# A change to a kernel

A Trainium2 kernel in raw Bass. Each change is traced through the code before it is run; then its result is given, and at the end why.

## The inputs

From the reference program:

~~~python
kernel_name = 'mk_conv_seq_d2_conv_nchw32_r4_f5168c'
~~~

The reference program's inputs, by name, type and shape:

~~~text
x: float32 [16, 32, 32, 32]
L0_conv_w1: float32 [32, 32, 3, 3]
L0_conv_b1: float32 [32]
L0_conv_w2: float32 [32, 64, 3, 3]
L0_conv_b2: float32 [32]
L0_conv_w3: float32 [32, 96, 3, 3]
L0_conv_b3: float32 [32]
L0_conv_w4: float32 [32, 128, 3, 3]
L0_conv_b4: float32 [32]
L0_conv_w5: float32 [32, 160, 3, 3]
L0_conv_b5: float32 [32]
L0_conv_w6: float32 [32, 160, 3, 3]
L0_conv_b6: float32 [32]
L0_conv_H: float32 [32, 32]
L1_conv_w1: float32 [192, 32, 1, 1]
L1_conv_w2: float32 [192, 1, 3, 3]
L1_conv_w3: float32 [32, 192, 1, 1]
~~~

## The kernel

This version passes the check below. Parts that the changes do not touch are left out, as marked.

~~~python
import numpy as np
import concourse.bass as bass
from concourse import mybir
from contextlib import ExitStack
F32 = mybir.dt.float32
F32R = mybir.dt.float32r
F16 = mybir.dt.float16
BF16 = mybir.dt.bfloat16
ALU = mybir.AluOpType
ACT = mybir.ActivationFunctionType
AX = mybir.AxisListType
B, C, S = 16, 32, 32
PX = S * S
NP = 128
PAIRS = B // 2
BATCH = 4
NB = B // BATCH
PLANES = 192
NG = PLANES // C
# ... lines 20 to 22 left out
MAGIC = 12582912.0
IN_BF16 = MAGIC + 0x4340
ZERO = 192.0
HALF = 512
GRANT = 4
MADE = 12
ROWS = 8
RUN = 2 * S
# ... lines 31 to 35 left out
PH = S // 2
FS = PH + 1
FIELD = FS * FS
CUT = 386
SLOT = 3 * CUT
# ... lines 41 to 45 left out
MIX = 9 * C
# ... lines 47 to 50 left out
def by_rows(pixels):
    return pixels.rearrange("p (a l b) -> p a b l", l=S, b=2)
# ... lines 53 to 58 left out
def dense_block(nc, block, semaphore, x_res, x_pads, x_mix, w_conv, bias, w_mix, h_cols, h_rows, b6, w_int, ident_in, keep):
    with ExitStack() as ctx:
        def sb(name, shape, dt=F32):
            return ctx.enter_context(nc.sbuf_tensor(name, shape, dt))
        sem = semaphore
# ... lines 64 to 69 left out
        hc = sb("hc", [NP, 3, S])
        hr = sb("hr", [96, S])
        bias_sb = sb("bias_sb", [NP, 4])
        b6_sb = sb("b6_sb", [NP, 1])
        ident, ones = keep.ident, keep.ones
        w2_sum = sb("w2_sum", [NP, NG])
        stat, top, top_d, inv = sb("stat", [NP, 3]), sb("top", [3, 1]), sb("top_d", [3, 3]), sb("inv", [NP, 3])
        x_own = [[sb(f"x_own{p}{u}", [NP, ROWS, RUN]) for u in range(2)] for p in range(2)]
        D = [[sb(f"D{f}{u}", [NP, 2, ROWS, RUN], F32R) for u in range(2)] for f in range(4)]
        r = [sb(f"r{u}", [64, 8, 2, S]) for u in range(2)]
        part = [sb(f"part{u}", [64, 8, 2, S]) for u in range(2)]
        F = [sb(f"F{u}", [NP, 2, HALF]) for u in range(2)]
        F_hl = [sb(f"F_hl{u}", [NP, 2, 2, HALF], F32R) for u in range(2)]
        X4 = [sb(f"X4{u}", [96, 2, HALF], F32R) for u in range(2)]
        Y = sb("Y", [NP, 2, 8, MIX])
        mix_raw = Y[:, 0, 0:2]
        Zt = sb("Zt", [96, 2, PX])
        St = sb("St", [NP, 2, PX // 4])
        xb = [sb(f"xb{p}", [NP, 2, PX // 4]) for p in range(2)]
        sums_ps = ctx.enter_context(nc.psum_tensor("sums_ps", [NP, 4, HALF], F32))
        mix_ps = ctx.enter_context(nc.psum_tensor("mix_ps", [NP, 4, HALF], F32))
# ... lines 91 to 110 left out
        s1_begun, s1_done, zt_done = sem("s1_begun"), sem("s1_done"), sem("zt_done")
        s3_done, st_done, sum_done = sem("s3_done"), sem("st_done"), sem("sum_done")
        xb_in = [sem(f"xb_in{p}") for p in range(2)]
        mx_done = keep.mx_done
        int_in, id_in, stat_ready, stat_turned = sem("int_in"), sem("id_in"), sem("stat_ready"), sem("stat_turned")
# ... lines 116 to 128 left out
        def conv_sums(s, u):
            return (mix_ps if is_first(s) else sums_ps)[:, 2 * u:2 * u + 2]
        def own_sum(s, u, f):
            return conv_sums(s, u)[64:NP, (f - 1) // 2, :]
        def side_sums(s, u, f):
            if f == 4:
                return conv_sums(s, u)[:, 0, :]
            return sums_ps[:, 2 * u + 1, :] if is_first(s) else mix_ps[:, u, :]
        def banks(p, u):
            return sums_ps if not u and is_before_last(p) else mix_ps
# ... lines 139 to 144 left out
        def is_last(s):
            return isinstance(s, int) and s == PAIRS
        def is_before_last(s):
            return isinstance(s, int) and s == PAIRS - 1
        def mixed(p, u):
            at = 0 if is_before_last(p) else PX // 4 * u
            return banks(p, u)[0:96, :, at:at + PX // 4] if is_before_last(p) else mix_ps[0:96, :, at:at + PX // 4]
        def no_next(s):
            return isinstance(s, int) and s >= PAIRS - 1
        @block.sync
        def _(sp):
# ... lines 156 to 187 left out
            sp.dma_start(hr[:], h_rows).then_inc(h_in, 16)
            sp.dma_start(mix_raw.rearrange("p k m -> p (k m)"), w_mix).then_inc(mix_in, 16)
            sp.dma_start(b6_sb[:], b6).then_inc(c_in, 16)
            sp.dma_start(ident[:], ident_in).then_inc(id_in, 16)
            def step(s, odd, batch):
# ... lines 193 to 225 left out
                sp.wait_ge(mx_done, p + GRANT)
# ... lines 227 to 229 left out
        def _(pool):
# ... lines 231 to 234 left out
            nc.gpsimd.memset(keep.c2_most[:], 0.0).then_inc(keep.made, 1)
            pool.wait_ge(w_quantised, 1)
            w_q = keep.w_q
            for g in range(NG):
                pool.wait_ge(own_ready[1], (2 + g // 3) * 3 + 1)
                values = w_q[:, W3:WX].rearrange("p (g t) -> p g t", t=16)[:, g, :]
                nc.gpsimd.tensor_tensor(
                    out=keep.diag[:, g], in0=keep.blocks[:].unsqueeze(1).broadcast_to([NP, 16, C]),
                    in1=values.unsqueeze(2).broadcast_to([NP, 16, C]), op=ALU.mult).then_inc(keep.made, 1)
            w3 = w_q[:, W1:W3].rearrange("p (g m) -> p g m", m=NP)
            pool.wait_ge(own_ready[1], 4 * 3 + 1)
            for half in (0, 64):
                nc.gpsimd.tensor_copy(keep.w3_swap[:, :, half:half + 64], w3[:, :, 64 - half:NP - half])\
                    .then_inc(keep.made, 1)
        @block.scalar
        def _(act):
# ... lines 251 to 289 left out
            def high_4(s, u):
# ... lines 291 to 293 left out
                for h in range(2):
                    k = slice(32 * h, 32 * h + 32)
                    last = nc.scalar.activation(X4[u][k, h], part[u][k].rearrange("p a b l -> p (a b l)"), ACT.Relu)
                last.then_inc(x4_hi[u], 1)
            def copy_4(u):
                for h in range(2):
                    k = slice(32 * h, 32 * h + 32)
                    last = nc.scalar.activation(X4[u][64:96, h], part[u][k].rearrange("p a b l -> p (a b l)"),
                                                ACT.Relu)
                last.then_inc(x4_copied[u], 1)
            def take_mix(p, u, groups=range(8)):
                n = p * 2 + u
                act.wait_ge(s1_done, p + GRANT)
                for g in groups:
                    act.wait_ge(y_done, n * 8 + g + 1)
                    nc.scalar.activation(Y[:, u, g], banks(p, u)[:, g % 4, 0:MIX], ACT.Copy).then_inc(y_out, 1)
# ... lines 310 to 331 left out
            def step(s, odd, batch):
# ... lines 333 to 369 left out
                if not is_before_last(s):
                    copy_4(1)
            steps(act, step)
            act.wait_ge(sum_done, 2 * PAIRS - 2)
            for q in range(4):
                nc.scalar.activation(fields_phase(keep, NB - 1, 0, q), values_phase(keep, NB - 1, 0, q), ACT.Copy)
            act.wait_ge(sum_done, 2 * PAIRS)
            for q in range(4):
                last = nc.scalar.activation(fields_phase(keep, NB - 1, 2, q), values_phase(keep, NB - 1, 2, q),
                                            ACT.Copy)
            last.then_inc(keep.last_fields, 1)
        @block.vector
        def _(dve):
            for free in (zt_done, st_done, mx_done):
                dve.sem_inc(free, GRANT)
# ... lines 385 to 392 left out
            def split_2(s, u):
                dve.wait_ge(high2_done[u], s + 1)
                for b in range(2):
                    last = nc.vector.scalar_tensor_tensor(
                        out=own(2, u, 1)[:, :, b, :], in0=part[u][:, :, b, :], scalar=0.0,
                        in1=own(2, u, 0)[:, :, b, :].bitcast(F32), op0=ALU.max, op1=ALU.subtract)
                last.then_inc(own_ready[u], 1)
# ... lines 400 to 421 left out
            def low_4(s, u):
                dve.wait_ge(x4_hi[u], s + 1)
                for h in range(2):
                    k, low = slice(32 * h, 32 * h + 32), slice(32 - 32 * h, 64 - 32 * h)
                    last = nc.vector.scalar_tensor_tensor(
                        out=X4[u][low, h], in0=part[u][k].rearrange("p a b l -> p (a b l)"), scalar=0.0,
                        in1=X4[u][k, h].bitcast(F32), op0=ALU.max, op1=ALU.subtract)
                last.then_inc(x4_lo[u], 1)
            def turn_s1(p, u):
                n = p * 2 + u
                dve.wait_ge(s1_done, p + (1 + GRANT + (u if is_before_last(p) else 0)))
                dve.wait_ge(s3_done, n + (GRANT - 1))
# ... lines 434 to 444 stand in the diff
                    dve.wait_ge(c_in, 32)
                    dve.wait_ge(xb_in[pair], (batch + 1) * 16)
                dve.wait_ge(st_done, p * 2 + u + (1 + GRANT))
                st = St[:, u].rearrange("p (l pi i) -> p pi l i", l=PH // 2, pi=2)
                xt = xb[pair][:, u].rearrange("p (l pi i) -> p pi l i", l=PH // 2, pi=2)
                for pi in range(2):
                    for a in range(2):
                        k = slice(64 * a, 64 * a + 64)
                        last = nc.vector.scalar_tensor_tensor(
                            out=keep.values[64 * pi:64 * pi + 64, batch, m, PH // 2 * a:PH // 2 * (a + 1), :],
                            in0=st[k, pi], scalar=b6_sb[k], in1=xt[k, pi], op0=ALU.add, op1=ALU.add)
                last.then_inc(sum_done, 1)
            def largest(p, odd, batch):
                dve.wait_ge(sum_done, p * 2 + 2)
                m = 2 * (1 - odd)
                nc.vector.tensor_reduce(keep.mx[:, bass.ts(p, 1)], keep.values[:, batch, m:m + 2],
                                        AX.XYZ, ALU.max, apply_absolute_value=True).then_inc(mx_done, 1)
            def largest_last(u):
                dve.wait_ge(sum_done, 2 * PAIRS - 1 + u)
                nc.vector.tensor_reduce(keep.mx[:, PAIRS - 1 + u:PAIRS + u], keep.values[:, NB - 1, 2 + u],
                                        AX.XY, ALU.max, apply_absolute_value=True).then_inc(mx_done, 1)
# ... lines 466 to 470 left out
            def link(ins):
                done[0] += 1
                ins.then_inc(chain, 1)
                dve.wait_ge(chain, done[0])
            def weight_peaks():
                w = w_raw[:].rearrange("p n m -> p (n m)")
                dve.wait_ge(int_in, 16)
                nc.vector.tensor_reduce(stat[:, 0:1], w[:, 0:W1], AX.X, ALU.max, apply_absolute_value=True)
                nc.vector.tensor_reduce(stat[:, 1:2], w[:, WX:W2], AX.X, ALU.max, apply_absolute_value=True)
                nc.vector.tensor_reduce(stat[:, 2:3], w[:, W1:W3], AX.X, ALU.max, apply_absolute_value=True)\
                    .then_inc(stat_ready, 1)
            def top_weights():
                dve.wait_ge(stat_turned, 1)
                dve.wait_ge(id_in, 16)
                link(nc.vector.tensor_reduce(top[:], sums_ps[0:3, 1, 0:NP], AX.X, ALU.max))
                nc.vector.tensor_scalar(top_d[:], ident[0:3, 0:3], top[:], None, ALU.mult).then_inc(top_ready, 1)
            def weight_scales():
                dve.wait_ge(spread, 1)
                link(nc.vector.tensor_scalar(keep.w_scale[:], sums_ps[:, 3, HALF - 3:HALF], 1.0 / QMAX, SMALL,
# ... lines 490 to 492 left out
            def quantise_weights():
                w = w_raw[:].rearrange("p n m -> p (n m)")
                for n, (a, b) in enumerate(((0, W1), (W3, W2), (W1, W3))):
                    last = nc.vector.tensor_scalar(w[:, a:b], w[:, a:b], inv[:, n:n + 1], MAGIC,
                                                   ALU.mult, ALU.add)
                link(last)
                link(nc.vector.tensor_scalar(keep.w_q[:], w[:, 0:W2], MAGIC, None, ALU.subtract))
            def sum_weights():
                w_q = keep.w_q
                link(nc.vector.tensor_reduce(w2_sum[:], w_q[:, WX:W2].rearrange("p (g t) -> p g t", t=9),
                                             AX.X, ALU.add))
                nc.vector.tensor_scalar(keep.w2_bias[:], w2_sum[:], -ZERO, None, ALU.mult)
                with nc.allow_low_precision("sums of at most 42, exact in bfloat16"):
                    nc.vector.tensor_reduce(keep.w3_sum[:], w_q[:, W1:W3].rearrange("p (g m) -> p m g", m=NP),
                                            AX.X, ALU.add)
                for q in range(4):
                    last = nc.vector.tensor_copy(keep.blocks[32 * q:32 * q + 32],
                                                 ident[32 * q:32 * q + 32, 32 * q:32 * q + 32])
                last.then_inc(w_quantised, 1)
# ... lines 512 to 516 left out
            def low_w(n):
                dve.wait_ge(w_hi, n + 1)
                cols = slice(64 if n in ALONE else 0, NP)
# ... lines 520 to 538 left out
            def step(s, odd, batch):
                p = s - 1
                before = 1 - odd, batch - odd
                if is_last(s):
                    turn_s1(p - 1, 1)
                    turn_back(p - 1, 0)
                    turn_back(p - 1, 1)
                    add_up(p - 1, 0, *before)
                    turn_s1(p, 0)
                    add_up(p - 1, 1, *before)
# ... lines 549 to 556 stand in the diff
                    return
                if is_first(s):
                    dve.wait_ge(zeroed, 2)
                if not is_second(s):
                    split(s, 1, 0)
                    if has_finish(s):
                        turn_s1(p - 1, 1)
                    split(s, 1, 1)
# ... lines 565 to 615 left out
                else:
                    turn_s1(p, 0)
# ... lines 618 to 620 left out
        def _(pe):
            pe.sem_inc(s3_done, GRANT)
            pe.sem_inc(s1_done, GRANT)
            def conv(s, u, f, n, bank, start):
                for d in TAPS:
                    for h, (wp, xp) in enumerate(((0, 0), (0, 1), (1, 0))):
                        last = nc.tensor.matmul(tap_out(conv_sums(s, u)[:, bank, :], d), w_hl[:, wp, n, d, :],
                                                tap_in(D[f][u][:, xp], d), start=start and d == 1 and h == 0,
                                                stop=d == 2 and h == 2, skip_group_check=True)
                return last
# ... lines 631 to 633 left out
            def turn_peaks():
                pe.wait_ge(id_in, 16)
                pe.wait_ge(stat_ready, 1)
                pe.wait_ge(added[0], 1)
                nc.tensor.transpose(sums_ps[0:3, 1, 0:NP], stat[:], ident[:]).then_inc(stat_turned, 1)
            def spread_weights():
                pe.wait_ge(top_ready, 1)
                pe.wait_ge(added[1], 1)
                nc.tensor.matmul(sums_ps[:, 3, HALF - 3:HALF], ones[0:3, :], top_d[:], start=True, stop=True)\
# ... lines 643 to 652 left out
            def conv0_first(u):
                for n, (w, x) in enumerate(((0, 0), (1, 0), (0, 1))):
# ... lines 655 to 661 left out
                    for d in TAPS:
                        last = nc.tensor.matmul(tap_out(conv_sums(0, u)[:, 0, :], d), w_hl[:, w, 0, d, :],
                                                tap_in(D[0][u][:, x], d), start=n == 0 and d == 1,
                                                stop=n == 2 and d == 2, skip_group_check=True)
                last.then_inc(conv0_done[u], 1)
# ... lines 667 to 669 left out
            def conv_alone(s, u, f, n):
                weights(s, n + 1)
                for d in TAPS:
                    for w, x in ((0, 1), (1, 0)):
                        last = nc.tensor.matmul(tap_out(side_sums(s, u, f), d), w_hl[:, w, n, d, :],
                                                tap_in(D[f - 1][u][:, x], d), start=d == 1 and w == 0,
                                                stop=d == 2 and w == 1, skip_group_check=True)
                last.then_inc(conv_done[u], 1)
# ... lines 678 to 692 left out
            def mix_ready(p, u):
                pe.wait_ge(f_lo[u], p + 1)
                if banks(p, u) is not sums_ps:
                    for done in (zt_done, st_done) if u else (zt_done,):
                        pe.wait_ge(done, p * 2 + GRANT)
# ... lines 698 to 700 left out
            def mix_rows(p, u, g):
                h, k = g // 4, slice(NP * (g % 4), NP * (g % 4) + NP)
                if g >= 4:
                    pe.wait_ge(y_out, (p * 2 + u) * 8 + (g - 3))
                elif banks(p, u) is sums_ps and g % 2 == 0:
                    pe.wait_ge(added[g // 2], 2 * PAIRS)
                y = banks(p, u)[:, g % 4, 0:MIX]
                for n, (wp, xp) in enumerate(((0, 0), (0, 1), (1, 0))):
                    nc.tensor.matmul(y, F_hl[u][:, xp, h, k], mix_hl[:, wp],
                                     start=n == 0, stop=False, skip_group_check=True)
            def mix_x4(p, u, g):
                nc.tensor.matmul(banks(p, u)[:, g % 4, 0:MIX], X4[u][:, g // 4, NP * (g % 4):NP * (g % 4) + NP],
                                 mix4_hl[:], start=False, stop=True, skip_group_check=True).then_inc(y_done, 1)
# ... lines 714 to 723 left out
            def stage1(p, *us):
                pe.wait_ge(y_out, p * 16 + 8 * (us[-1] + 1))
                pe.sem_inc(s1_begun, 1)
                out = banks(p, us[0])
                for d in range(3):
                    for j in range(4):
                        k = slice(32 * j, 32 * j + 32)
                        for dy in range(3):
                            at = 96 * d + 32 * dy
                            y = Y[k, us[0]:us[-1] + 1, :, at:at + 32].rearrange("k u g o -> k (u g) o")
                            last = nc.tensor.matmul(out[32 * dy:32 * dy + 32, j, 0:PX // 4 * len(us)], hc[k, d], y,
                                                    start=d == 0, stop=d == 2, skip_group_check=True)
                last.then_inc(s1_done, 1)
            def stage3(p, u):
                pe.wait_ge(zt_done, p * 2 + (u + 1 + GRANT))
                zt = Zt[:, u, :].rearrange("p (o q l) -> p q o l", q=4, o=C)
                for q in range(4):
# ... lines 741 to 746 stand in the diff
                                     skip_group_check=True)
            def step(s, odd, batch):
                p = s - 1
                dct = not is_first(s)
                if is_last(s):
                    mix_ready(p, 0)
                    for g in range(4):
# ... lines 754 to 760 left out
                    pe.wait_ge(zt_done, p * 2 + GRANT)
                    for u in range(2):
                        stage3(p - 1, u)
                    stage1(p, 0)
                    mix_ready(p, 1)
                    mix_x4_ready(p, 1)
                    for g in range(4):
                        mix_rows(p, 1, g)
                        mix_x4(p, 1, g)
                    stage3(p, 0)
                    for g in range(4, 8):
                        mix_rows(p, 1, g)
                        mix_x4(p, 1, g)
# ... lines 774 to 781 stand in the diff
                    pe.wait_ge(sum_done, p * 2 + 2)
                    idle(1)
                    return
                if is_first(s):
                    conv0_first(0)
                    conv0_first(1)
                    conv0_on(0, 0)
                    conv0_on(0, 1)
# ... lines 790 to 809 left out
                if has_finish(s):
                    pe.wait_ge(y_out, p * 16 + 8)
                    stage3(p - 1, 0)
                    stage3(p - 1, 1)
# ... lines 814 to 827 left out
            for _ in range(8):
                nc.tensor.matmul(mix_ps[:, 3, 0:NP], ones[:], ones[:], start=True, stop=True)
            steps(pe, step)
def quantised_block(nc, block, semaphore, out, keep):
    w_q, fields, ident, ones = keep.w_q, keep.fields, keep.ident, keep.ones
    minus_zero, zero_pt, c2_most, w3_swap, diag = (
        keep.minus_zero, keep.zero_pt, keep.c2_most, keep.w3_swap, keep.diag)
    with ExitStack() as ctx:
        def sb(name, shape, dt=F32):
            return ctx.enter_context(nc.sbuf_tensor("q_" + name, shape, dt))
        def sem(name):
            return semaphore("q_" + name)
        stat = sb("stat", [NP, 3])
        top = sb("top", [1, 3])
        sc = sb("sc", [NP, 3, 5])
        last_scale = sb("last_scale", [NP, 1])
        w1_bias = sb("w1_bias", [NP, NG])
        xq = sb("xq", [NP, NB, SLOT])
        x_low = xq[:].bitcast(BF16).rearrange("p b (n k) -> p (b n) k", k=2)[:, :, 0]
        I = sb("I", [NP, NG, NB, SLOT], F16)
        by_tile = I[:].rearrange("p g b (k n) -> p (g b k n)", n=CUT).rearrange("p (t n) -> p t n", n=2 * CUT)
# ... lines 849 to 857 stand in the diff
        turned_ps, spread_ps = ps[:, 6], ps[:, 7]
        chain = sem("chain")
        stat_ready, turned, top_ready, spread = sem("stat_ready"), sem("turned"), sem("top_ready"), sem("spread")
        scale_ready, scaled, inverse = sem("scale_ready"), sem("scaled"), sem("inverse")
        xq_ready, xq_act = sem("xq_ready"), sem("xq_act")
        w1_summed, w1_bias_ready = sem("w1_summed"), sem("w1_bias_ready")
        c1_folded, c2_folded = sem("c1_folded"), sem("c2_folded")
        c2_last, c2_last_dve, c2_relu = sem("c2_last"), sem("c2_last_dve"), sem("c2_relu")
        c2_half = sem("c2_half")
        c1_done, c1_out, c1_out_dve = sem("c1_done"), sem("c1_out"), sem("c1_out_dve")
# ... lines 868 to 874 left out
        def _(sp):
            for b in range(NB):
                for n, (h, cols) in enumerate(c3_pieces(b)):
                    sp.wait_ge(c3_out, 2 * b + n + 1)
                    at = slice(HALF * h + cols.start, HALF * h + cols.stop)
# ... lines 880 to 884 left out
        def _(act):
            act.sem_inc(c2_out, GRANT)
# ... lines 887 to 900 left out
            with act.Fori(0, NG - 1) as g:
                for b in range(NB):
                    act.wait_ge(c2_done, g * NB + (b + 1))
                    nc.scalar.activation(I[:, g, b, 0:PX], ps[:, 2 * b:2 * b + 2].rearrange("p k n -> p (k n)"),
                                         ACT.Relu, bias=keep.w2_bias[:, bass.ts(g, 1)]).then_inc(c2_out, 1)
            for b in (0, 2):
                act.wait_ge(c2_done, (NG - 1) * NB + (b + 1))
                for h in range(2):
                    at = slice(HALF * h, HALF * h + HALF)
                    nc.scalar.activation(I[:, NG - 1, b, at], ps[:, 2 * b + h], ACT.Relu,
                                         bias=keep.w2_bias[:, NG - 1:NG]).then_inc(c2_last, 1)
                act.wait_ge(c2_last_dve, b // 2 + 1)
                nc.scalar.activation(I[:, NG - 1, b + 1, 0:PX], I[:, NG - 1, b + 1, 0:PX], ACT.Relu).then_inc(c2_relu, 1)
            act.wait_ge(c2_relu, 2)
            act.wait_ge(scale_ready, 3)
            for b in range(NB):
                mine = slice(5 if b == 0 else 4, NG)
                nc.scalar.activation(Iq[:, mine, b, 0:PX], I[:, mine, b, 0:PX], ACT.Identity, bias=zero_pt[:],
                                     scale=sc[:, 2, 3:4]).then_inc(q3_act, 1)
        @block.vector
        def _(dve):
            dve.sem_inc(c2_folded, GRANT)
            done = [0]
            def link(ins):
                done[0] += 1
                ins.then_inc(chain, 1)
                dve.wait_ge(chain, done[0])
            def rescale(n, between=None):
                v = sc[:, n]
                if n:
                    dve.wait_ge(scaled, n)
# ... lines 932 to 938 stand in the diff
                dve.wait_ge(spread, n + 1)
                if n:
                    link(nc.vector.tensor_scalar(v[:, 1:2], spread_ps[:, 0:1], v[:, 0:1], SMALL * QMAX,
                                                 ALU.mult, ALU.max))
                    nc.vector.reciprocal(v[:, 4:5], v[:, 1:2]).then_inc(inverse, 1)
                    nc.vector.tensor_scalar(v[:, 2:3], v[:, 1:2], 1.0 / QMAX, None, ALU.mult).then_inc(scaled, 1)
                    dve.wait_ge(inverse, n)
                    nc.vector.scalar_tensor_tensor(out=v[:, 3:4], in0=v[:, 4:5], scalar=QMAX, in1=v[:, 0:1],
                                                   op0=ALU.mult, op1=ALU.mult).then_inc(scale_ready, 1)
                else:
                    nc.vector.tensor_scalar(v[:, 2:3], spread_ps[:, 0:1], 1.0 / QMAX, SMALL,
                                            ALU.mult, ALU.max).then_inc(scaled, 1)
                    dve.wait_ge(scaled, 1)
                    nc.vector.reciprocal(v[:, 3:4], v[:, 2:3]).then_inc(scale_ready, 1)
                dve.wait_ge(scale_ready, n + 1)
            def keep_w1_bias():
# ... lines 955 to 962 stand in the diff
                                        ALU.mult, ALU.add).then_inc(xq_ready, 1)
            def fold_pair(i):
                dve.wait_ge(c1_out, 2 * i + 2)
                if i == 1:
                    nc.vector.tensor_tensor(out=c1_most[:], in0=c1_pair(by_tile, 0), in1=c1_pair(by_tile, 1),
                                            op=ALU.max).then_inc(c1_folded, 1)
                else:
                    dve.wait_ge(c1_folded, i - 1)
                    nc.vector.tensor_tensor(out=c1_most[:], in0=c1_most[:], in1=c1_pair(by_tile, i),
                                            op=ALU.max).then_inc(c1_folded, 1)
            since = 1
            for m, n in enumerate(C1_DVE):
                until = sum(pair[1] < n - 2 for pair in C1_PAIRS)
                for i in range(since, until):
                    fold_pair(i)
# ... lines 978 to 984 stand in the diff
                dve.wait_ge(c1_out, len(C1_ACT) - 1 + n)
                dve.wait_ge(c1_folded, len(C1_PAIRS) - 1)
                nc.vector.tensor_tensor(out=c1_most[:, n], in0=c1_most[:, n],
                                        in1=by_tile[:, C1_ACT[n - 2]], op=ALU.max).then_inc(c1_folded, 1)
# ... lines 989 to 998 stand in the diff
                for at, ready in ((slice(0, two), q2_first), (slice(two, SLOT), q2_ready)):
                    for b in range(2):
                        nc.vector.tensor_scalar(q2[:, 0, b, at], I[:, 0, b, at], sc[:, 1, 3:4], ZERO,
                                                ALU.mult, ALU.add).then_inc(ready, 1)
            def quantise(g, par, batches=range(NB)):
                for b in batches:
                    nc.vector.tensor_scalar(q2[:, par, b], I[:, g, b, :], sc[:, 1, 3:4], ZERO,
                                            ALU.mult, ALU.add).then_inc(q2_ready, 1)
            def peaks(g):
                for b in range(NB):
                    dve.wait_ge(c2_out, g * NB + (b + 1 + GRANT))
                    dve.wait_ge(c2_folded, g * NB + (b - 1 + GRANT))
                    most = c2_most[:, b % 2]
                    nc.vector.tensor_tensor(out=most, in0=most, in1=I[:, g, b, 0:PX],
                                            op=ALU.max).then_inc(c2_folded, 1)
            def last_peaks(g):
                for b in range(NB):
                    dve.wait_ge(c2_out, g * NB + (b + 1 + GRANT))
                    dve.wait_ge(c2_folded, g * NB + ((b - 1 if b < 2 else b) + GRANT))
                    most = c2_most[:, b % 2 if b < 2 else 0]
                    nc.vector.tensor_tensor(out=most, in0=most, in1=I[:, g, b, 0:PX],
                                            op=ALU.max).then_inc(c2_folded, 1)
                    if b == 1:
                        dve.wait_ge(c2_folded, g * NB + (2 + GRANT))
                        link(nc.vector.tensor_tensor(out=c2_most[:, 0], in0=c2_most[:, 0], in1=c2_most[:, 1],
                                                     op=ALU.max))
            def take_last(b):
# ... lines 1026 to 1032 stand in the diff
                link(nc.vector.tensor_tensor(out=c2_most[:, 0], in0=c2_most[:, 0], in1=I[:, NG - 1, 0, 0:PX],
                                             op=ALU.max))
                link(nc.vector.tensor_tensor(out=c2_most[:, 1, 0:HALF], in0=c2_most[:, 0, 0:HALF],
                                             in1=c2_most[:, 0, HALF:PX], op=ALU.max))
            def fold_third():
                most = c2_most[:, 1, 0:HALF]
                for h in range(2):
# ... lines 1040 to 1048 stand in the diff
            with dve.Fori(0, NG // 2 - 1) as k:
                for par in range(2):
                    peaks(k * 2 + par)
                    quantise(k * 2 + (par + 2), par)
            last_peaks(NG - 2)
            take_last(1)
            fold_first()
# ... lines 1056 to 1062 stand in the diff
                    if b >= 2:
                        dve.wait_ge(stored[b % 2][h], 16)
                    dve.wait_ge(c3_done, 2 * b + n + 1)
                    at = slice(HALF * h + cols.start, HALF * h + cols.stop)
                    nc.vector.scalar_tensor_tensor(
                        out=res[:, b % 2, at], in0=c3_home(ps, b, n), scalar=last_scale[:],
                        in1=keep.values[:, b].rearrange("p m l i -> p (m l i)")[:, at],
                        op0=ALU.mult, op1=ALU.add).then_inc(c3_out, 1)
            for b in range(NB):
                for mine in (slice(0, 2), slice(2, 5)) if b == 0 else (slice(0, 4),):
                    nc.vector.tensor_scalar(Iq[:, mine, b, 0:PX], I[:, mine, b, 0:PX], sc[:, 2, 3:4], ZERO,
                                            ALU.mult, ALU.add).then_inc(q3_ready, 1)
                if b == 0:
                    dve.wait_ge(scaled, 3)
                    nc.vector.tensor_tensor(out=last_scale[:], in0=sc[:, 2, 2:3], in1=keep.w_scale[:, 2:3],
                                            op=ALU.mult).then_inc(scale_read, 1)
                    dve.wait_ge(scale_read, 1)
                if b:
                    add_result(b - 1)
            add_result(NB - 1)
# ... lines 1083 to 1090 stand in the diff
                nc.tensor.matmul(spread_ps[:, 0:1], ones[0:1, :], top[0:1, n:n + 1],
                                 start=True, stop=True).then_inc(spread, 1)
            def keep_busy(count, bank=5):
                for _ in range(count):
                    nc.tensor.matmul(ps[:, bank], w_q[:, 0:NP], w_q[:, 0:HALF], start=True, stop=True)
            def sum_w1():
                for g in range(NG):
                    last = nc.tensor.matmul(ps[:, 5, g:g + 1], w_q[:, NP * g:NP * g + NP], minus_zero[:, 0:1],
                                            start=True, stop=True)
                last.then_inc(w1_summed, 1)
# ... lines 1101 to 1103 left out
            def offset(n):
                for h in range(2):
                    nc.tensor.matmul(c1_slot(ps, n)[:, h], w_q[:, NP * (n // 6):NP * (n // 6) + NP],
                                     minus_zero[:, 0:CUT], start=True, stop=False, skip_group_check=True)
            for n in C1_AHEAD:
                offset(n)
            for n in range(C1_TILES):
                if n >= 4:
                    mine, out_by = (C1_DVE, c1_out_dve) if n - 4 in C1_DVE else (C1_ACT, c1_out)
# ... lines 1113 to 1119 left out
                for h in range(2):
                    at = CUT * (2 * (n % 6) + h)
                    last = nc.tensor.matmul(c1_slot(ps, n)[:, h], w_q[:, NP * (n // 6):NP * (n // 6) + NP],
                                            x_low[:, at:at + CUT], start=n not in C1_OFFSET, stop=True,
                                            skip_group_check=True)
                last.then_inc(c1_done, 1)
            pe.wait_ge(c1_out_dve, len(C1_DVE))
            for last in range(2, -1, -1):
                pe.wait_ge(c1_out, len(C1_ACT) - last)
# ... lines 1129 to 1135 stand in the diff
            pe.wait_ge(inverse, 1)
            keep_busy(1)
            pe.wait_ge(scale_ready, 2)
            keep_busy(2)
            def c2_pair(g, two):
                par, sets = g % 2, (g * NB + two) // 2
                if g or two:
# ... lines 1143 to 1145 left out
                if g:
                    pe.wait_ge(c2_out, (g - 1) * NB + two + 2 + GRANT)
                for n, quarter in enumerate(zip(*(c2_tile(row, col) for row in range(2) for col in range(2)))):
# ... lines 1149 to 1152 left out
                    for row, col, b, h, pi, u, v, first, final in quarter:
                        rows = slice(64 * row, 64 * row + 64)
# ... lines 1155 to 1157 left out
                        last = nc.tensor.matmul(
# ... lines 1159 to 1161 left out
                            stop=final and row != b, skip_group_check=True)
                        if final and row == b:
                            last.then_inc(c2_half, 1)
                last.then_inc(c2_done, 2)
# ... lines 1166 to 1168 left out
            def zero_points(*banks):
                for bank in banks:
                    nc.tensor.matmul(ps[:, bank], keep.w3_sum[:], minus_zero[:], start=True, stop=False,
                                     skip_group_check=True)
            pe.wait_ge(c2_last, 2)
            pe.wait_ge(c2_last_dve, 1)
# ... lines 1175 to 1180 left out
            pe.wait_ge(c2_last_dve, 2)
            keep_busy(2, 4)
            pe.wait_ge(chain, C2_LINKS)
# ... lines 1184 to 1190 left out
            for b in range(NB):
# ... lines 1192 to 1194 left out
                for n, (h, cols) in enumerate(c3_pieces(b)):
                    bank = c3_home(ps, b, n)
                    if n == 2:
                        pe.wait_ge(c3_out, 1)
                        nc.tensor.matmul(bank, keep.w3_sum[:], minus_zero[:, cols], start=True, stop=False,
                                         skip_group_check=True)
                    for g in range(NG):
# ... lines 1202 to 1206 left out
                        last = nc.tensor.matmul(bank, w3,
                                                Iq[:, g, b, HALF * h + cols.start:HALF * h + cols.stop], start=False,
                                                stop=g == NG - 1, skip_group_check=True)
                    last.then_inc(c3_done, 1)
def c2_tile(row, col):
    for b, h in ((0, 0), (0, 1), (1, 0), (1, 1)) if row == 0 else ((1, 0), (1, 1), (0, 0), (0, 1)):
        pi = col ^ b
        taps = [(u, v) for u in range(2) for v in ((row,) if row == pi else (0, 1))]
        for n, (u, v) in enumerate(taps):
# ... lines 1216 to 1222 stand in the diff
C1_PAIRS = list(zip(C1_ACT[0:-2:2], C1_ACT[1:-2:2]))
C1_OFFSET = C1_DVE + [0, 1, 2, 5, 8, 10, 13, 15, 18, 21, 23, 26, 28, 31, 33, 35]
C1_AHEAD = [0, 1, 2]
def c3_pieces(b):
    whole = slice(0, HALF)
    return [(0, whole), (1, whole)] if b < NB - 1 else [(0, whole), (1, slice(0, HALF // 2)), (1, slice(HALF // 2, HALF))]
def c3_home(ps, b, n):
    return ps[:, 0, 0:HALF // 2] if n == 2 else ps[:, 2 * b + n, c3_pieces(b)[n][1]]
def c1_slot(ps, n):
    return ps[:, 2 * (n % 4):2 * (n % 4) + 2, 0:CUT]
# ... lines 1233 to 1236 left out
    return by_tile[:, a:b + 1:b - a]
class Kept:
    pass
def program(nc, x_res, x_pads, x_mix, w_conv, bias, w_mix, h_cols, h_rows, b6, w_int, ident, out):
    keep = Kept()
    with ExitStack() as ctx:
        def sb(name, shape, dt=F32):
# ... lines 1244 to 1250 stand in the diff
        keep.minus_zero, keep.zero_pt = sb("minus_zero", [NP, HALF], BF16), sb("zero_pt", [NP, 1])
        keep.c2_most = sb("c2_most", [NP, 2, PX], F16)
        keep.w3_swap = sb("w3_swap", [NP, NG, NP], BF16)
        keep.diag = sb("diag", [NP, NG, 16, C], BF16)
        keep.w2_bias = sb("w2_bias", [NP, NG])
        keep.w3_sum = sb("w3_sum", [NP, NP], BF16)
        keep.w_scale = sb("w_scale", [NP, 3])
        keep.w_q = sb("w_q", [NP, W2], BF16)
# ... lines 1259 to 1264 stand in the diff
def lay_out(a):
    f = {n: np.asarray(v) for n, v in a.items()}
    groups = ((0, (1, 2)), (0, (3, 4)), (1, (0, 2)), (1, (3, 4)), (2, (3, 4)), (3, (0, 4)))
    w_conv = np.zeros((4, C, len(groups), 3, 2, 2, C), np.float32)
    for n, (feature, convs) in enumerate(groups):
        for h, conv in enumerate(convs):
            if conv:
                w = f[f"L0_conv_w{conv}"][:, C * feature:C * feature + C]
# ... lines 1273 to 1276 left out
    x_pads = np.zeros((B, 4, C, ROWS, 2, S), np.float32)
    for q, u in enumerate((0, 2, -2, 4)):
        for a, b in np.ndindex(8, 2):
            if 0 <= 4 * a + b + u < S:
# ... lines 1281 to 1283 left out
    w6 = f["L0_conv_w6"].transpose(1, 3, 2, 0).reshape(5, C, MIX)
# ... lines 1285 to 1287 left out
    x_mix = f["x"].reshape(B, C, 8, 2, 2, S).transpose(0, 1, 3, 2, 4, 5)
    H = f["L0_conv_H"]
    order = np.arange(S).reshape(2, PH // 2, 2).transpose(0, 2, 1).reshape(S)
    h_cols = np.zeros((4, S, 3, S), np.float32)
    h_rows = np.zeros((3, S, S), np.float32)
    for d in range(3):
        lo, hi = max(0, 1 - d), min(S, S + 1 - d)
        h_rows[d, :, lo:hi] = H.T[:, lo + d - 1:hi + d - 1]
    h_cols[:] = h_rows.transpose(1, 0, 2)[:, :, order]
    j = np.arange(S).reshape(8, 2, 2).transpose(1, 0, 2).reshape(S)
    h_rows = h_rows[:, j].reshape(3, S, PH, 2).transpose(0, 1, 3, 2)
    b6 = np.tile(f["L0_conv_b6"], 4)[:, None]
    w1 = np.zeros((BATCH, C, NG, BATCH, C), np.float32)
    w3 = np.zeros((BATCH, C, NG, BATCH, C), np.float32)
    for m in range(BATCH):
        w1[m, :, :, m, :] = f["L1_conv_w1"].reshape(NG, C, C).transpose(2, 0, 1)
        w3[m, :, :, m, :] = f["L1_conv_w3"].reshape(C, NG, C).transpose(2, 1, 0)
    w2 = np.tile(f["L1_conv_w2"].reshape(NG, C, 9).transpose(1, 0, 2).reshape(C, NG * 9), (4, 1))
    w_x = np.zeros((2, 2, C, NG, 2, 2, 2, 2), np.float32)
    taps = f["L1_conv_w2"].reshape(NG, C, 3, 3)
# ... lines 1308 to 1312 left out
    x_res = f["x"].reshape(PAIRS, 2, C, PH, 2, 2, PH // 2, 2).transpose(0, 5, 7, 2, 1, 6, 4, 3)
    w_int = np.concatenate([w1.reshape(NP, -1), w3.reshape(NP, -1), w_x.reshape(NP, -1), w2], 1)
    return {
        "x_res": x_res.reshape(PAIRS, NP, 2 * PX // 4), "x_pads": x_pads.reshape(B, NP, DSZ), "w_conv": w_conv.reshape(NP, 6, 3 * NP), "bias": bias,
        "x_mix": x_mix.reshape(B, C, PX), "w_mix": w_mix.reshape(NP, 2 * MIX), "h_cols": h_cols.reshape(NP, 3 * S), "h_rows": h_rows.reshape(96, S),
        "b6": b6, "w_int": w_int,
        "ident": np.eye(NP, dtype=np.float32),
    }
def kernel(**inputs):
# ... lines 1322 to 1331 left out
    got = np.asarray(r.results[0]["out_0"]).reshape(NB, 2, 2, C, BATCH, PH, PH)
    return np.ascontiguousarray(got.transpose(0, 4, 3, 6, 1, 5, 2)).reshape(B, C, S, S)
~~~

## The check

Each version is built for the chip and then run in the instruction-level simulator with its race detector on. The run must end, and the outputs must be finite and agree with the reference within bounds. A version can fail by a data race, a semaphore race, a deadlock, NaN or inf, wrong values, a read of memory that it has not written, or a refusal by the build. The simulator fills memory that was never written with NaN and refuses most reads of bytes that still belong to an earlier tile.

## Change 1, to the kernel above

~~~diff
--- before.py
+++ after.py
@@ -434,11 +434,20 @@
                 nc.vector.transpose(
                     Zt[:, u, :].rearrange("p (o l) -> p o l", l=S),
                     mixed(p, u).rearrange("p j (g o) -> p o g j", o=C)).then_inc(zt_done, 1)
+            def turn_s1_last():
+                dve.wait_ge(s1_done, PAIRS - 1 + (2 + GRANT))
+                dve.wait_ge(s3_done, 2 * PAIRS - 1 + (GRANT - 1))
+                for half in range(2):
+                    o = slice(C // 2 * half, C // 2 * (half + 1))
+                    nc.vector.transpose(
+                        Zt[:, 1, :].rearrange("p (o l) -> p o l", l=S)[:, o],
+                        mixed(PAIRS - 1, 1).rearrange("p j (g o) -> p o g j", o=C)[:, o]).then_inc(zt_done, 1)
             def turn_back(p, u):
                 dve.wait_ge(s3_done, p * 2 + u + (1 + GRANT))
                 nc.vector.transpose(
                     St[:, u].rearrange("p (l i) -> p l i", i=C),
-                    banks(p, u)[:, 2 + u, 0:PX // 4].rearrange("p (o l) -> p l o", o=C)).then_inc(st_done, 1)
+                    (sums_ps if is_before_last(p) else mix_ps)[:, 2 + u, 0:PX // 4].rearrange("p (o l) -> p l o", o=C))\
+                    .then_inc(st_done, 1)
             def add_up(p, u, odd, batch):
                 m, pair = 2 * (1 - odd) + u, 1 - odd
                 if u == 0:
@@ -549,8 +558,10 @@
                     turn_back(p, 0)
                     add_up(p, 0, odd, batch)
                     largest(p - 1, *before)
-                    turn_s1(p, 1)
+                    turn_s1_last()
                     largest_last(0)
+                    dve.wait_ge(mx_done, GRANT + PAIRS)
+                    nc.vector.tensor_reduce(keep.most[:], keep.mx[:, 0:PAIRS], AX.X, ALU.max).then_inc(keep.most_ready, 1)
                     turn_back(p, 1)
                     add_up(p, 1, odd, batch)
                     largest_last(1)
@@ -741,6 +752,16 @@
                     last = nc.tensor.matmul(banks(p, u)[32 * q:32 * q + 32, 2 + u, 0:PX // 4], hr[:], zt[:, q],
                                             start=True, stop=True, skip_group_check=True)
                 last.then_inc(s3_done, 1)
+            def stage3_last():
+                zt = Zt[:, 1, :].rearrange("p (o q l) -> p q o l", q=4, o=C)
+                for half in range(2):
+                    pe.wait_ge(zt_done, 2 * PAIRS + (half + GRANT))
+                    for q in range(4):
+                        last = nc.tensor.matmul(
+                            sums_ps[32 * q:32 * q + 32, 3, NP * half:NP * half + NP], hr[:],
+                            zt[:, q, C // 2 * half:C // 2 * (half + 1)], start=True, stop=True,
+                            skip_group_check=True)
+                last.then_inc(s3_done, 1)
             def idle(count):
                 for _ in range(count):
                     nc.tensor.matmul(sums_ps[:, 0], keep.w_q[:, 0:NP], keep.minus_zero[:], start=True, stop=True,
@@ -774,8 +795,8 @@
                     stage1(p, 1)
                     pe.wait_ge(keep.made, MADE)
                     pe.wait_ge(st_done, p * 2 + (1 + GRANT))
-                    idle(5)
-                    stage3(p, 1)
+                    idle(2)
+                    stage3_last()
                     idle(2)
                     pe.wait_ge(st_done, p * 2 + (2 + GRANT))
                     idle(5)
@@ -849,9 +870,9 @@
         x_cuts = xq[:].rearrange("p b (k n) -> p (b k) n", n=CUT)
         f_cuts = fields[:].rearrange("p b (k n) -> p (b k) n", n=CUT)
         Iq = I[:].bitcast(BF16)
-        c1_peak = sb("c1_peak", [NP, len(C1_DVE) + 1])
+        c1_tree = sb("c1_tree", [NP, TREE + len(C1_DVE)], F16)
         c1_most = sb("c1_most", [NP, 2, 2 * CUT], F16)
-        c2_peak = sb("c2_peak", [NP, 3])
+        c2_tree = sb("c2_tree", [NP, HALF // 2 + 2], F16)
         q2 = sb("q2", [NP, 2, NB, SLOT], BF16)
         res = sb("res", [NP, 2, BATCH * PH * PH])
         ps = ctx.enter_context(nc.psum_tensor("ps", [NP, 8, HALF], F32))
@@ -932,7 +953,7 @@
                     link(nc.vector.tensor_tensor(out=v[:, 0:1], in0=sc[:, n - 1, 2:3],
                                                  in1=keep.w_scale[:, n - 1:n], op=ALU.mult))
                 dve.wait_ge(turned, n + 1)
-                nc.vector.tensor_reduce(top[0:1, n:n + 1], turned_ps[0:1, 0:NP], AX.X, ALU.max)\
+                nc.vector.tensor_reduce(top[0:1, n:n + 1], turned_ps[0:1, 0:NP if n else 2 * NP], AX.X, ALU.max)\
                     .then_inc(top_ready, 1)
                 if between:
                     between()
@@ -955,8 +976,6 @@
                 dve.wait_ge(w1_summed, 1)
                 nc.vector.tensor_copy(w1_bias[:], ps[:, 5, 0:NG]).then_inc(w1_bias_ready, 1)
             dve.wait_ge(keep.made, MADE)
-            dve.wait_ge(keep.mx_done, GRANT + PAIRS + 1)
-            nc.vector.tensor_reduce(stat[:, 0:1], keep.mx[:], AX.X, ALU.max).then_inc(stat_ready, 1)
             rescale(0, between=keep_w1_bias)
             for cuts in (slice(0, 2), slice(2, 6), slice(6, 9)):
                 nc.vector.tensor_scalar(x_cuts[:, cuts], f_cuts[:, cuts], sc[:, 0, 3:4], IN_BF16,
@@ -978,7 +997,7 @@
                 since = max(since, until)
                 dve.wait_ge(c1_done, n + 1)
                 nc.vector.tensor_scalar(c1_tile(by_tile, n), c1_slot(ps, n), 0.0, 0.0, ALU.max, ALU.max,
-                                        accum_out=c1_peak[:, m:m + 1]).then_inc(c1_out_dve, 1)
+                                        accum_out=c1_tree[:, TREE + m:TREE + m + 1]).then_inc(c1_out_dve, 1)
             for i in range(since, len(C1_PAIRS)):
                 fold_pair(i)
             for n in range(2):
@@ -989,10 +1008,9 @@
             dve.wait_ge(c1_out_dve, len(C1_DVE))
             dve.wait_ge(c1_folded, len(C1_PAIRS) + 1)
             link(nc.vector.tensor_tensor(out=c1_most[:, 0], in0=c1_most[:, 0], in1=c1_most[:, 1], op=ALU.max))
-            link(nc.vector.tensor_tensor(out=c1_most[:, 1, 0:CUT], in0=c1_most[:, 0, 0:CUT],
+            link(nc.vector.tensor_tensor(out=c1_tree[:, 0:TREE], in0=c1_most[:, 0, 0:CUT],
                                          in1=c1_most[:, 0, CUT:2 * CUT], op=ALU.max))
-            link(nc.vector.tensor_reduce(c1_peak[:, len(C1_DVE):], c1_most[:, 1, 0:CUT], AX.X, ALU.max))
-            nc.vector.tensor_reduce(stat[:, 1:2], c1_peak[:], AX.X, ALU.max).then_inc(stat_ready, 1)
+            nc.vector.tensor_reduce(stat[:, 1:2], c1_tree[:], AX.X, ALU.max).then_inc(stat_ready, 1)
             rescale(1)
             def quantise_halves():
                 two = 2 * FIELD
@@ -1026,7 +1044,7 @@
                 dve.wait_ge(c2_done, (NG - 1) * NB + (b + 1))
                 nc.vector.tensor_scalar(I[:, NG - 1, b, 0:PX], ps[:, 2 * b:2 * b + 2].rearrange("p k n -> p (k n)"),
                                         keep.w2_bias[:, NG - 1:NG], 0.0, ALU.add, ALU.max,
-                                        accum_out=c2_peak[:, b // 2:b // 2 + 1]).then_inc(c2_last_dve, 1)
+                                        accum_out=c2_tree[:, (HALF + b) // 2:(HALF + b) // 2 + 1]).then_inc(c2_last_dve, 1)
             def fold_first():
                 dve.wait_ge(c2_last, 2)
                 dve.wait_ge(c2_folded, (NG - 1) * NB + GRANT)
@@ -1040,9 +1058,8 @@
                     dve.wait_ge(c2_last, 3 + h)
                     link(nc.vector.tensor_tensor(out=most, in0=most,
                                                  in1=I[:, NG - 1, 2, HALF * h:HALF * h + HALF], op=ALU.max))
-                link(nc.vector.tensor_tensor(out=c2_most[:, 0, 0:HALF // 2], in0=most[:, 0:HALF // 2],
+                link(nc.vector.tensor_tensor(out=c2_tree[:, 0:HALF // 2], in0=most[:, 0:HALF // 2],
                                              in1=most[:, HALF // 2:HALF], op=ALU.max))
-                link(nc.vector.tensor_reduce(c2_peak[:, 2:3], c2_most[:, 0, 0:HALF // 2], AX.X, ALU.max))
             quantise_halves()
             quantise(0, 0, range(2, NB))
             quantise(1, 1)
@@ -1056,7 +1073,7 @@
             take_last(3)
             fold_third()
             dve.wait_ge(c2_last_dve, 2)
-            nc.vector.tensor_reduce(stat[:, 2:3], c2_peak[:], AX.X, ALU.max).then_inc(stat_ready, 1)
+            nc.vector.tensor_reduce(stat[:, 2:3], c2_tree[:], AX.X, ALU.max).then_inc(stat_ready, 1)
             rescale(2)
             def add_result(b):
                 for n, (h, cols) in enumerate(c3_pieces(b)):
@@ -1083,8 +1100,15 @@
         @block.tensor
         def _(pe):
             def spread_stat(n, between=None):
-                pe.wait_ge(stat_ready, n + 1)
-                nc.tensor.transpose(turned_ps[0:1, 0:NP], stat[:, n:n + 1], ident[:]).then_inc(turned, 1)
+                if n:
+                    pe.wait_ge(stat_ready, n)
+                    nc.tensor.transpose(turned_ps[0:1, 0:NP], stat[:, n:n + 1], ident[:]).then_inc(turned, 1)
+                else:
+                    pe.wait_ge(keep.most_ready, 1)
+                    nc.tensor.transpose(turned_ps[0:1, 0:NP], keep.most[:], ident[:])
+                    pe.wait_ge(keep.mx_done, GRANT + PAIRS + 1)
+                    nc.tensor.transpose(turned_ps[0:1, NP:2 * NP], keep.mx[:, PAIRS:PAIRS + 1], ident[:])\
+                        .then_inc(turned, 1)
                 if between:
                     between()
                 pe.wait_ge(top_ready, n + 1)
@@ -1129,7 +1153,7 @@
                 keep_busy(2, 1)
             pe.wait_ge(c1_folded, len(C1_PAIRS) + 1)
             keep_busy(2)
-            for links in range(LINKS + 1, LINKS + 4):
+            for links in range(LINKS + 1, LINKS + 3):
                 pe.wait_ge(chain, links)
                 keep_busy(1)
             spread_stat(1, between=lambda: keep_busy(2))
@@ -1216,7 +1240,8 @@
             yield row, col, b, h, pi, u, v, n == 0, n == len(taps) - 1
 C2_TURNS = {4: 2, 8: 6, 10: 8}
 LINKS = 0
-C2_LINKS = LINKS + 10
+C2_LINKS = LINKS + 8
+TREE = CUT
 C1_TILES = 6 * NG
 C1_DVE = [3, 7, 11, 16, 20, 25, 29, 32]
 C1_ACT = [n for n in range(C1_TILES) if n not in C1_DVE]
@@ -1244,7 +1269,7 @@
             return ctx.enter_context(nc.sbuf_tensor(name, shape, dt))
         keep.fields = sb("fields", [NP, NB, SLOT])
         keep.values = sb("values", [NP, NB, BATCH, PH, PH])
-        keep.mx = sb("mx", [NP, PAIRS + 1])
+        keep.mx, keep.most = sb("mx", [NP, PAIRS + 1]), sb("most", [NP, 1])
         keep.ident, keep.ones = sb("ident", [NP, NP]), sb("ones", [NP, NP])
         keep.magic = sb("magic", [NP, 1])
         keep.blocks = sb("blocks", [NP, C], BF16)
@@ -1259,6 +1284,7 @@
         def semaphore(name):
             return ctx.enter_context(nc.semaphore(name))
         keep.made, keep.last_fields, keep.mx_done = semaphore("made"), semaphore("last_fields"), semaphore("mx_done")
+        keep.most_ready = semaphore("most_ready")
         block = ctx.enter_context(nc.Block())
         dense_block(nc, block, semaphore, x_res, x_pads, x_mix, w_conv, bias, w_mix, h_cols, h_rows, b6, w_int, ident, keep)
         quantised_block(nc, block, semaphore, out, keep)
~~~

### Trace

1. The hunks, in order.
 - `turn_s1_last` is new: two DVE transposes of the last half-pair into `Zt[:, 1]`, each with one `zt_done` increment. `turn_back` now reads `sums_ps` bank 3 for p=15, u=1.
 - The last DVE step calls `turn_s1_last`, then reduces `keep.mx[:, 0:16]` into `keep.most`, which increments `most_ready`.
 - `stage3_last` on PE makes eight matmuls into `sums_ps` bank 3. `idle(5)` becomes `idle(2)`.
 - `c1_peak` becomes `c1_tree` (F16, 394 wide) and `c2_peak` becomes `c2_tree` (F16, 258 wide).
 - `rescale` reads 256 columns for n=0. The wait on `mx_done` and the `stat[:, 0:1]` reduce go.
 - One link goes from the c1 fold and one from `fold_third`; two `accum_out` targets move.
 - `spread_stat` splits on n. The PE chain loop shortens. `C2_LINKS` goes from 10 to 8. `keep.most` and `most_ready` are allocated.

2. Counts of `turn_s1_last`. The old call had p=15, u=1, n=31, so it waited `s1_done` at 15+1+4+1=21 and `s3_done` at 31+3=34. The new lines wait for 15+2+4=21 and 32-1+3=34. `zt_done` stands at 4+31=35 after `turn_s1(15, 0)`, then goes to 36 and 37. `stage3_last` waits `2 * PAIRS + (half + GRANT)`, that is 36 and 37. No printed later wait on `zt_done` counts past that, so the extra increment disturbs nothing.

3. Shapes of the halves. `mixed(15, 1)` is `mix_ps[0:96, :, 0:256]`, seen as [96, 32 o, 8 g, 4 j]; each o is one 32-wide block. A half has 16 blocks, 512 elements, and writes `Zt[:, 1]` columns 0:512 or 512:1024. On PE, `zt[:, q, 16 o]` has 16*8=128 columns, matching `NP * half:NP * half + NP`. The two halves fill 0:256 in (o l) order, which is what `turn_back` unpacks.

4. Does the second half's `start=True` damage the first half in bank 3? The Trainium skill's PSUM page says that such a matmul clears bits over the bank and quadrants, not data, and nothing accumulates here. The first 128 columns keep their values.

5. Who else is in the banks? While PE runs half 0, DVE may still transpose half 1 out of `mix_ps`; PE writes `sums_ps`, so the banks differ. That explains the move from `mix_ps` bank 3. The earlier reader of `sums_ps` bank 3 is `turn_s1(15, 0)`, whose increment made 35, below the 36 waited for. `turn_back(15, 0)` reads bank 2, and PE waits `st_done` for 35 first. `idle` writes bank 0. DVE then reads bank 3 after `s3_done` reaches 30+1+1+4=36, given by the last matmul of `stage3_last`; matmuls complete in program order, so one increment covers all eight. In `Zt[:, 1]` the concurrent PE read and DVE write touch disjoint columns.

6. Does `turn_back` differ for other pairs? `banks(p, 0)` was already `sums_ps` only for p=15, and elsewhere both forms give `mix_ps`. Only (15, 1) moves, together with its producer.

7. `keep.most`. `largest` runs for p=0..14, 15 increments; `largest_last(0)` makes 16, writing column 15. The wait `GRANT + PAIRS` is 20 = 4+16, so the read of columns 0:16 follows the completion of its same-engine writers. `largest_last(1)` writes column 16 and makes 21.

8. `spread_stat(0)`. PE waits `most_ready` 1, transposes into columns 0:128, then waits `mx_done` 21 and transposes column 16 into 128:256. Only the second increments `turned`; in-order completion covers the first. DVE reduces exactly 256 written columns. `turned_ps` is bank 6 of the new `ps`, which may overlie `mix_ps`; PE has by then waited `st_done` for 36 and `sum_done` for 32, so `turn_s1_last` is over.

9. The removed DVE wait on `mx_done` 21. What leaned on it? The write of `top` follows `turned` 1, which follows PE's wait for 21, so the order still holds transitively. `w1_bias` is written after `turned` and `w1_summed`. The wait on `made` stays. `stat[:, 0:1]` now has no writer, and no printed line reads it.

10. `stat_ready` is now 1 after c1 and 2 after c2. `spread_stat(n)` waits for n: 1 and 2. That matches.

11. F16 trees. `c1_tree[:, 0:386]` gets 386 results of a max over `CUT` pairs; columns 386..393 are the eight `C1_DVE` accumulators. All 394 are written before the reduce: the link covers the tree, `c1_out_dve` 8 the rest. In `c2_tree`, b=1 gives 513//2=256 and b=3 gives 515//2=257, beside 0:256. Both are in range and covered by the link and `c2_last_dve` 2.

12. Is an F16 `accum_out` accurate and legal? The comment "sums of at most 42" over six groups implies weights within 7, so magnitudes like 32*49=1568 stay exact in F16 if activations use the same range. The operation is a max, which needs no wide accumulator. The one printed `allow_low_precision` guards an add. The Trainium skill states only an int32 refusal for accumulator reads, so a refusal has no printed support, though some doubt stays.

13. Space: about 1.25 KiB more per partition in the second block, where the printed tensors come to about 158 KiB. The dense phase grows by 4 bytes.

14. Chain counts. Before: c1 3, `rescale(1)` 2, `last_peaks` 1, `fold_first` 2 gives 8; `fold_third` gives 9, 10, 11, 12. Now: c1 2, then 4, 5, 7; `fold_third` gives 8, 9, 10. The PE loop for 1 and 2 fits. `C2_LINKS` = 8 now means after the h=0 fold, where 10 meant after h=1. Both are two before the end of `fold_third`, so any hidden wait written relative to it still lands within reachable counts; no deadlock follows.

15. Does 8 drop an ordering? Link 8 follows `c2_last` 3 only; link 9 follows `c2_last` 4. If PE then wrote bank 5, ACT's read of `ps[:, 5]` for b=2, h=1 could be unordered. The printed filler beside the wait is `keep_busy(2, 4)`, in bank 4; the lines around it, 1175 to 1180 and 1184 to 1190, are left out and may hold their own `c2_last` waits. This stays open, not a shown fault.

16. Weighing. No printed line breaks. The riskiest new access, PE writing bank 3 while DVE still transposes, is closed by `sums_ps[32 * q:32 * q + 32, 3, ...]` behind the wait on `zt_done`. The lowered `C2_LINKS` is the main remaining doubt, as a possible PSUM conflict; the F16 accumulator comes second. The forecast is a pass.

Verdict before the run: it passes the check (chance of passing: 68 in 100).

### Result

The version passed the check. It also gave the right result on a Trainium2 chip.

## Why change 1 passed

A near version failed with a data race:

~~~text
PsumBankConflict: PSUM bank conflict (core 0): PE WRITE(mix_ps) and the earlier DVE READ(mix_ps) both use PSUM bank 7, partitions 0-31, and nothing orders them: the earlier instruction is DVE instruction #388 and engine PE is only synchronized with DVE instructions through #387.
Prior Instruction I-2055 : DVE StreamTranspose out=[dt.float32@Zt_set+1536:[[2048, 96], [1, 512]]] in=[dt.float32@mix_ps_set+16:[[2048, 96], [1, 16], [32, 8], [512, 4]]]  update:S[zt_done]++1
[cut]
~~~

From that version to this one:

~~~diff
--- before.py
+++ after.py
@@ -447,5 +447,6 @@
                 nc.vector.transpose(
                     St[:, u].rearrange("p (l i) -> p l i", i=C),
-                    banks(p, u)[:, 2 + u, 0:PX // 4].rearrange("p (o l) -> p l o", o=C)).then_inc(st_done, 1)
+                    (sums_ps if is_before_last(p) else mix_ps)[:, 2 + u, 0:PX // 4].rearrange("p (o l) -> p l o", o=C))\
+                    .then_inc(st_done, 1)
             def add_up(p, u, odd, batch):
                 m, pair = 2 * (1 - odd) + u, 1 - odd
@@ -758,5 +759,5 @@
                     for q in range(4):
                         last = nc.tensor.matmul(
-                            banks(PAIRS - 1, 1)[32 * q:32 * q + 32, 3, NP * half:NP * half + NP], hr[:],
+                            sums_ps[32 * q:32 * q + 32, 3, NP * half:NP * half + NP], hr[:],
                             zt[:, q, C // 2 * half:C // 2 * (half + 1)], start=True, stop=True,
                             skip_group_check=True)
~~~

The place most easily broken is `stage3_last`. PE starts half 0 once `zt_done` reaches 20, while DVE may still run the second transpose of `turn_s1_last`, which reads `mixed(PAIRS - 1, 1)`: all four banks of `mix_ps`, partitions 0 to 95.

It holds because PE writes `sums_ps[32 * q:32 * q + 32, 3, ...]`, a different bank. The last reader there, `turn_s1(7, 0)`, raised `zt_done` to 19, and PE waits for 20. `turn_back` then reads the same `sums_ps` bank 3 after `s3_done` reaches 20.

The near version wrote `banks(PAIRS - 1, 1)[..., 3, ...]`, which is `mix_ps` bank 3. Its message names this pair: PE's write of `mix_ps` against DVE #388, whose `mix_ps_set+16` and `Zt_set+1536` mark the second half, with PE ordered only through #387, likely half 0.

The deciding rule, that two engines may not touch one PSUM bank and quadrant unordered, is on the Trainium skill's PSUM page and in the message. The old `stage3(p, 1)` could write that bank because it waited for the whole transpose's single increment, 20. The near version on a chip: not run.

The trace in hindsight. The forecast was right, and step 5 decided it: PE on `sums_ps` bank 3 while DVE reads `mix_ps`, with the order given by the waits on `zt_done` and `s3_done`, though its counts are wrong. Step 6 correctly limits the moved read to u=1 of the last pair, but misnumbers that pair.

Steps 1 to 3 and 5 to 9 are false in their pair numbers or counts: `B` is 16, so `PAIRS = B // 2` is 8 and the last pair is p=7, not 15. The waits are 13 on `s1_done` and 18 on `s3_done` in `turn_s1_last`, 20 and 21 on `zt_done` in `stage3_last`, 20 on `s3_done` in `turn_back`, and 12 and then 13 on `mx_done`; PE waits for 19 and 20 on `st_done` and 16 on `sum_done`. `keep.most` reduces columns 0:8 of `keep.mx`, and `largest_last(1)` writes column 8. The increments scale with `PAIRS` as the waits do, so the orderings those steps conclude still hold.

Step 15 rests on left-out lines around `C2_LINKS`. The recount agrees: 10 stood after the h=1 fold, 8 stands after h=0. The passing run shows no conflict met there, though the unseen waits stay unread. Step 12 rests on a guessed activation range; the pass settles the build's acceptance of the F16 accumulators and these values. Step 13's 158 counts thousands of bytes, which is about 154 KiB; it leans on sizes whose definitions are partly left out, and the build's success settles the space.

To carry over. When one transfer out of PSUM is split so that its consumer starts after the first part, check that the consumer writes no bank and quadrant that the later part still reads, and that the reader of its output moved to the new bank with it.
